# Graph attention, linear attention and mixture-of-experts layer over sorted edges

A Trainium2 kernel in raw Bass, and a series of changes to it. Each change is traced through the code, then its result is given.

The kernel sorts the edges on the vector engine, cuts them into groups of 256 and runs the groups through rings of eight buffers: `pool` gathers rows of `table_d`, and `pe` sums them through one-hot matmuls, which `dve` adds into `acc`. The linear attention branch is computed before the gathers, and `pool` adds its rows into `base`. After the groups `dve` and `act` form the ELU, the residual in `base`, a layer norm written to `acc` and a router that picks two experts for each row. `pool` scatters the normed rows, part by part, into slots of 128 rows in `slots_d`; `pe`, `act` and `dve` run one expert on each slot, `sp` stores the results in `expert_d`, and `pool` gathers them back for `merge`. The engines have separate instruction streams and are ordered only by counted semaphores.

## The inputs

The reference program's inputs, by name, type and shape:

~~~text
x: float32 [6250, 256]
src: int32 [206250]
dst: int32 [206250]
L0_gnn_W: float32 [256, 64]
L0_gnn_Wl: float32 [4, 64]
L0_gnn_Wr: float32 [4, 64]
L0_gnn_b: float32 [64]
L0_mix_t: float32 [4]
L0_mix_w_qkv: float32 [256, 384]
L0_mix_mem_kv: float32 [2, 4, 32, 4]
L0_mix_w_out: float32 [128, 256]
L0_mix_b_out: float32 [256]
L0_mix_g_out: float32 [256]
L0_mix_g_pre: float32 [256]
L0_ffn_router_w: float32 [8, 256]
L0_ffn_w1: float32 [8, 256, 256]
L0_ffn_b1: float32 [8, 256]
L0_ffn_w2: float32 [8, 256, 256]
L0_ffn_b2: float32 [8, 256]
~~~

## The kernel

This version passes the check below. Parts that the changes do not touch are left out, as marked.

~~~python
import concourse.bass as bass
from concourse import mybir
from contextlib import ExitStack
ALU = mybir.AluOpType
ACT = mybir.ActivationFunctionType
AX = mybir.AxisListType
F32 = mybir.dt.float32
I32 = mybir.dt.int32
U32 = mybir.dt.uint32
P = 128
LN_EPS = 1e-5
TINY = 1e-12
ROW_BITS = 7
NODE_BITS = 13
PAD_NODE = (1 << NODE_BITS) - 1
KEY_BASE = 0x20000000
def make_plan(levels):
    plan = []
    for k in range(1, ROW_BITS + 1):
        plan += [("plain", "A", k, j) for j in range(k - 1, -1, -1)]
    for k in range(ROW_BITS + 1, levels + 1):
        plan.append(("enter", "B", k, k - 1))
# ... lines 23 to 26 left out
def inner(x, w, part):
    v = x[:, part[0]:part[1], :].rearrange("p t (g b l) -> p (t g) b l", b=2, l=w)
    return v[:, :, 0, :], v[:, :, 1, :]
def directed(x, w, a, d, part):
    v = x[:, part[0]:part[1], :].rearrange("p t (g d a b l) -> p (t g) d a b l", d=2, a=a, b=2, l=w)
    return v[:, :, d, :, 0, :], v[:, :, d, :, 1, :]
# ... lines 33 to 58 left out
        def pick(x, d):
            v = x[:, 0:12, :].rearrange("p (q d b) m -> p q d b m", d=2, b=2)
            return v[:, :, d, 0, :], v[:, :, d, 1, :]
# ... lines 62 to 68 left out
def run(eng, n, unroll, head, body):
    end = head + (n - head) // unroll * unroll
    for i in range(head):
        body(i, i % unroll)
    if end > head:
        with eng.Fori(0, (end - head) // unroll) as turn:
            for u in range(unroll):
                body(turn * unroll + (head + u), (head + u) % unroll)
    for i in range(end, n):
        body(i, i % unroll)
def after(eng, sem, i, lag, per=1):
    if isinstance(i, int) and i < lag:
        return
    eng.wait_ge(sem, (i - lag + 1) * per)
def bcast(ap, axis, n):
    v = ap.unsqueeze(axis)
    shape = list(v.shape)
    shape[axis] = n
    return v.broadcast_to(shape)
def gps_layer(nc, x, src, dst, W, Wl, Wr, gnn_b, w_qkv, mem_kv, w_out, b_out, g_out, g_pre,
              router_w, w1, b1, w2, b2, out):
    N, D = x.shape
    E = src.shape[0]
    HD, C = Wl.shape
    _, MH, MD, MEM = mem_kv.shape
    HID = MH * MD
    NE, _, F = w1.shape
    T = -(-N // P)
    TAIL = N - (T - 1) * P
    SCALE = float(MD) ** -0.5
    KC = D // P
    TS = 7
    NS = T // TS
    PARTS = ((0, 2), (2, 5), (5, 7))
    SLOTS = [(2 * TS * P * (b - a) + NE * (P - 1)) // P for a, b in PARTS]
    SLOT0 = [sum(SLOTS[:p]) for p in range(len(PARTS))]
    NSLOT = sum(SLOTS)
    assert T == TS * NS and HID == P and D == HD * C and F == D
    BLK = P * P
    NB = -(-E // BLK)
    LEVELS = (NB * BLK - 1).bit_length()
    assert NB == 13 and LEVELS == 18 and N <= PAD_NODE
    FULL = (NB - 1) * BLK
    ROWS = (E - FULL) // P
    REST = E - FULL - ROWS * P
    HALVES = ((0, 8), (8, NB))
    GT = 2
    GE = GT * P
    RING = 8
    HOTS = 8
    NG = (E + T * (GE - 1)) // GE
    GW = C + HD
    RW = D + HD
    GC = -(-NG // P)
    assert RING % HOTS == 0 and NB * BLK - E >= GE
    plan = make_plan(LEVELS)
    enters = [(n, s) for n, s in enumerate(plan) if s[0] == "enter"]
    table_d = nc.dram_tensor("gather_table", (T * P, GW), F32).ap()
    sorted_d = nc.dram_tensor("sorted_edges", (NB * BLK * 2,), F32).ap()
    groups_d = nc.dram_tensor("group_table", (2, P * GC), I32).ap()
    bases_d = nc.dram_tensor("group_bases", (P * GC,), F32).ap()
    slots_d = [nc.dram_tensor(f"slot_rows{p}", (n * P, D), F32).ap() for p, n in enumerate(SLOTS)]
    expert_d = [nc.dram_tensor(f"expert_rows{p}", (n * P, D), F32).ap() for p, n in enumerate(SLOTS)]
    with ExitStack() as ctx:
        def sb(name, shape, dt=F32):
            return ctx.enter_context(nc.sbuf_tensor(name, shape, dt))
        def sem(name):
            return ctx.enter_context(nc.semaphore(name))
        ps = ctx.enter_context(nc.psum_tensor("ps", [P, 8, 512], F32))
# ... lines 138 to 143 left out
        sign7 = sb("sign7", [P, 1])
        eps_t = sb("eps_t", [P, 1])
        base = sb("base", [P, T, D])
        mv = sb("mv", [P, T, 2])
        rstd = sb("rstd", [P, T])
        rstd1 = sb("rstd1", [P, T])
        nmr = sb("nmr", [P, T])
        rsc = sb("rsc", [P, T])
        tmpT = sb("tmpT", [P, T])
        el_all = sb("el_all", [P, T, HD + 1])
        big = sb("big", [P, T * RW])
        kv = big[:, 0:T * 2 * HID].rearrange("p (t c) -> p t c", t=T)
        att = big[:, 0:T * D].rearrange("p (t c) -> p t c", t=T)
        acc = big[:, :].rearrange("p (t c) -> p t c", t=T)
        n_sort = NB * P
        A_Q, A_TB = 0, T * HID
        A_E = A_TB + T * GW
        A_K = A_E + 2 * n_sort
        A_END1 = A_K + 3 * n_sort
        A_W1, A_W2 = 0, NE * KC * F
        A_B = A_W2 + NE * KC * D
        A_F = A_B + 2 * NE * D
        A_END2 = max(A_F + TS * D + 18 * D, A_END1 + P * GC)
        A_G = A_K
# ... lines 168 to 179 left out
        low = arena[:, A_F:A_F + TS * D].rearrange("p (t c) -> p t c", t=TS)
        def pages(first, n):
            return [arena[:, A_F + (TS + first + i) * D:A_F + (TS + first + i + 1) * D] for i in range(n)]
        slot_y, hidT, slot_o, tokT = pages(0, 4), pages(4, 2), pages(6, 3), pages(9, 3)
# ... lines 184 to 194 left out
        CQ = GW + HD
# ... lines 196 to 226 left out
        DLAG, PLAG = 5, 1
        trow = sb("trow", [3, P * GC + RING], I32)
        kd = [sb(f"kd{i}", [P, GT, 2]) for i in range(RING)]
        def ring(start, n, width):
            return [arena[:, start + i * GT * width:start + (i + 1) * GT * width].rearrange("p (c w) -> p c w", c=GT) for i in range(n)]
# ... lines 232 to 303 left out
        s_acc = sem("s_acc")
        s_ew = sem("s_ew")
        s_pd = sem("s_pd")
        s_carry = sem("s_carry")
        s_carry_pool = sem("s_carry_pool")
        s_carry_sp = sem("s_carry_sp")
        s_fill = sem("s_fill")
        s_eexp = sem("s_eexp")
        s_sd = sem("s_sd")
        s_y = sem("s_y")
        s_yadd = sem("s_yadd")
        s_yTp = sem("s_yTp")
        s_yT = sem("s_yT")
# ... lines 317 to 335 left out
        at = {}
        def sl(i, n=1):
            return slice(i, i + n) if isinstance(i, int) else bass.ds(i, n)
        NW = 14
        FIRST = 1
        assert RING * GE <= FIRST * BLK
        EARLY = 30
        LATE = [(EARLY, 39), (39, T)]
        COUNTS = [0, 0, 13, 8, 12, 16]
        assert sum(COUNTS) == T
        CTX = [(0, 21), (21, T)]
        ROWS_AT = 6
        CHUNKS = [(0, 11), (11, 24), (24, 38), (38, T)]
        assert (LEVELS - ROW_BITS) == ROWS_AT + len(CHUNKS) + 1
        pd = [0]
        seen = {}
        def part_of(j):
            return max(p for p in range(len(PARTS)) if SLOT0[p] <= j)
        def stores_before(q, j):
            return 16 * len(range(q, j, len(slot_o)))
        LATE_ST = NS - 1
        AT = {"elu": 0, "x2": 1, "stats": 2, "sd": 3, "rstd": 4, "max": 5, "y": 5, "lexp": 6, "turn": 6, "top": 7, "copy": 7, "logits": 8,
              "add": 9, "max6": 16, "lexp6": 17, "top6": 18, "rank": 20, "slots": 21}
        MERGE = {}
        for t in range(PARTS[0][0] * TS, PARTS[0][1] * TS):
            MERGE[SLOT0[1] + 10 + 2 * t] = t
        for t in range(PARTS[1][0] * TS, PARTS[1][1] * TS):
            MERGE[SLOT0[2] + 9 + (t - PARTS[1][0] * TS) * 5 // 4] = t
        LAG = 4
        assert max(MERGE) < NSLOT + LAG and len(MERGE) == PARTS[1][1] * TS and NS == 7
        def merged_by(s):
            return [t for q, t in MERGE.items() if q == s - 3 and t % TS == TS - 1]
        def gathered(g, u):
            return (g - u) * (16 * GT // RING) + 16 * GT
        def loaded(g, u):
            return (g - u) * (16 // RING) + 16
        def blocks_of(eng, row, g):
            return nc.values_load_multi_w_load_instructions(
                trow[row:row + 1, sl(g, RING)], engines=[eng.engine], min_val=0, max_val=T - 1,
                skip_runtime_bounds_check_because="DVE clamps the block to T - 1 where it works the table out, and the rest of the row is zero")[1]
        def experts_of(eng, j):
            return nc.values_load_multi_w_load_instructions(
                expert[0:1, j:j + 8], engines=[eng.engine], min_val=0, max_val=NE - 1,
                skip_runtime_bounds_check_because="DVE clamps the expert to NE - 1 where it works the table out, and the rest of the row is zero")[1]
        @block.vector
        def _(dve):
            n = [0]
            def step(ins, name=None):
                ins.then_inc(s_step, 1)
                n[0] += 1
                if name:
                    at[name] = n[0]
                dve.wait_ge(s_step, n[0])
            dve.wait_ge(s_const, 5)
            step(dve.memset(eps_t[:, :], LN_EPS))
            step(dve.memset(ctxm[:, :], 0.0))
            step(dve.memset(before_j[:, :, :], 0.0), "nought")
            step(dve.tensor_copy(lane[:, :], lane_i[:, :]))
            step(dve.tensor_scalar(nthr[:, :], lane[:, 0:T], -float(P), 0.5, ALU.mult, ALU.add))
            step(dve.tensor_reduce(sign7[:, :], ident[:, :].rearrange("p (a b) -> p a b", b=2)[:, :, 1], AX.X, ALU.add))
            step(dve.tensor_scalar(sign7[:, :], sign7[:, :], 2.0, -1.0, ALU.mult, ALU.add))
            step(dve.memset(el_all[:, :, HD:HD + 1], 1e30), "const")
            dve.wait_ge(s_once, 1)
# ... lines 399 to 414 left out
                ins = dve.bn_aggr(mv[:, t, :], stats[:, t, :])
            step(ins, "mv")
            dve.wait_ge(s_aonce, 1)
            step(dve.reciprocal(rstd[:, :], tmpT[:, :]))
            step(dve.scalar_tensor_tensor(out=nmr[:, :], in0=mv[:, :, 0], scalar=-1.0, in1=rstd[:, :], op0=ALU.mult, op1=ALU.mult), "nmr")
            step(dve.tensor_scalar(rstd1[:, :], rstd[:, :], 1.0, None, ALU.add))
            step(dve.tensor_tensor(tmpT[:, :], mv[:, :, 1], rstd[:, :], ALU.mult))
            step(dve.tensor_tensor(tmpT[:, :], tmpT[:, :], rstd[:, :], ALU.mult), "norm2")
            dve.wait_ge(s_aonce, 2)
            step(dve.tensor_scalar(tmpT[:, :], tmpT[:, :], TINY, None, ALU.max))
            step(dve.reciprocal(rsc[:, :], tmpT[:, :]))
            step(dve.tensor_scalar(rsc[:, :], rsc[:, :], float(D) ** 0.5, None, ALU.mult), "rsc")
            q4 = q_all[:, :, :].rearrange("p t (h d) -> p (t h) d", h=MH)
            def attention(level, place):
# ... lines 429 to 433 left out
                if piece == (2, 1):
# ... lines 435 to 438 left out
                    step(dve.tensor_scalar(kmx[:, 2:3], kmx[:, 0:1], -1.0, None, ALU.mult), "nkmx")
                    dve.wait_ge(s_base, T)
                    step(dve.tensor_scalar(kdiag[:, :], ident[:, :], kmx[:, 0:1], None, ALU.mult), "kdiag")
                if piece == (2, 2):
# ... lines 443 to 582 left out
            def one_hot(g, u):
                dve.wait_ge(s_loc, g + 1)
                after(dve, s_agg, g, HOTS)
                dve.tensor_tensor(hot[u % HOTS][:, :, :], bcast(plane, 1, GT), bcast(loc[u % 2][:, :], 2, P), ALU.is_equal).then_inc(s_hot, 1)
            def weigh(g, u):
                par = u % 2
                dve.wait_ge(s_e, g + 1)
                e4 = bcast(pw, 3, C)
                x4 = bcast(gat[u][:, :, 0:C], 2, HD)
                dve.tensor_tensor(wx[par][:, :, 0:D].rearrange("p c (h d) -> p c h d", h=HD), x4, e4, ALU.mult).then_inc(s_wx, 1)
            def add_up(g, par, b):
                dve.wait_ge(s_agg, g + 1)
                if isinstance(g, int) and g == 0:
                    dve.wait_ge(s_zero, 2)
                after(dve, s_acc, g, 1)
                dve.tensor_tensor(acc[:, bass.ds(b, 1), :], ps[:, 4 + par:5 + par, 0:RW], acc[:, bass.ds(b, 1), :], ALU.add).then_inc(s_acc, 1)
            def group(g, u):
                now = g if isinstance(g, int) else NG // 2
                thinks = 2 <= now < NG + 2
                if u == 0:
                    home[0] = blocks_of(dve, 1, g)
                if thinks:
                    logit(g - 2, (u - 2) % RING, 0)
                if now < NG:
                    one_hot(g, u)
                if thinks:
                    logit(g - 2, (u - 2) % RING, 1)
                if 5 <= now < NG + 5:
                    add_up(g - 5, (u - 5) % 2, home[0][u])
                if thinks:
                    logit(g - 2, (u - 2) % RING, 2)
                if 3 <= now < NG + 3:
                    weigh(g - 3, (u - 3) % RING)
# ... lines 616 to 619 left out
            def did(ins, name=None):
                ins.then_inc(s_pd, 1)
                pd[0] += 1
                if name:
                    seen[name] = pd[0]
                dve.wait_ge(s_pd, pd[0])
            dn = [den[:, k_, :].rearrange("p (t h) -> p t h", t=TS) for k_ in range(2)]
            def tiles(st):
                return slice(st * TS, st * TS + TS)
            def average(st):
                rows = acc[:, tiles(st), :]
                heads = rows[:, :, 0:D].rearrange("p t (h d) -> p t h d", h=HD)
                did(dve.tensor_scalar(dn[0], rows[:, :, D:RW], TINY, None, ALU.max))
                did(dve.reciprocal(dn[1], dn[0]))
                did(dve.tensor_tensor(heads, heads, bcast(dn[1], 3, C), ALU.mult))
                did(dve.tensor_tensor(heads, heads, bcast(bcast(gnnb_t[:, :], 1, HD), 1, TS), ALU.add))
                did(dve.tensor_scalar(low, rows[:, :, 0:D], 0.0, None, ALU.min), ("neg", st))
            def elu(st):
                rows = acc[:, tiles(st), 0:D]
                dve.wait_ge(s_eexp, st + 1)
                did(dve.scalar_tensor_tensor(out=rows, in0=rows, scalar=0.0, in1=low, op0=ALU.max, op1=ALU.add), ("elu", st))
            def residual(st):
                x2 = base[:, tiles(st), :]
                did(dve.scalar_tensor_tensor(out=x2, in0=acc[:, tiles(st), 0:D], scalar=-1.0, in1=x2, op0=ALU.add, op1=ALU.add))
            def moments(st):
                for t in range(TS):
                    ins = dve.bn_stats(st2[:, t, :], base[:, st * TS + t, :])
                did(ins)
                for t in range(TS):
                    ins = dve.bn_aggr(mv2[:, st * TS + t, :], st2[:, t, :])
                did(ins, ("mv", st))
            def scales(st):
                r = tiles(st)
                dve.wait_ge(s_sd, st + 1)
                did(dve.reciprocal(ln2[:, 1, r], ln2[:, 0, r]))
                did(dve.tensor_scalar(ln2[:, 3, r], ln2[:, 1, r], 1.0, None, ALU.add))
                did(dve.scalar_tensor_tensor(out=ln2[:, 2, r], in0=mv2[:, r, 0], scalar=-1.0, in1=ln2[:, 1, r], op0=ALU.mult, op1=ALU.mult), ("nmr", st))
            r3 = [rt[:, k_, :].rearrange("p (t e) -> p t e", t=TS) for k_ in range(3)]
            logits = ps[:, 7, 0:TS * NE].rearrange("p (t e) -> p t e", t=TS)
            def most(st):
                dve.wait_ge(s_lg, (st + 1) * TS)
                did(dve.tensor_reduce(rs[:, 0, :], logits, AX.X, ALU.max))
                did(dve.tensor_tensor(r3[0], logits, bcast(rs[:, 0, :], 2, NE), ALU.subtract), ("lsub", st))
# ... lines 663 to 684 left out
            def ranks(p):
# ... lines 686 to 699 left out
                did(dve.tensor_tensor(count, upto[:, :, n_ - 1], total[:, :, 0], ALU.subtract))
                did(dve.tensor_scalar(count, count, float(P - 1), None, ALU.add))
                did(dve.tensor_copy(ints.bitcast(I32), count))
                did(dve.tensor_scalar(count.bitcast(I32), ints.bitcast(I32), ROW_BITS, None, ALU.logical_shift_right))
                did(dve.tensor_copy(need, count.bitcast(I32)))
                did(dve.tensor_tensor_scan(ends, ones[:, 0:NE], need, 0.0, ALU.mult, ALU.add))
                did(dve.tensor_tensor(first, ends, need, ALU.subtract))
                did(dve.scalar_tensor_tensor(out=first, in0=first, scalar=float(P), in1=total[:, :, 0], op0=ALU.mult, op1=ALU.subtract))
                did(dve.tensor_tensor(place, ps[:, 7, 0:w_].rearrange("p (t e) -> p t e", e=NE), total.rearrange("p e t -> p t e"), ALU.add), ("ranked", p))
                did(dve.tensor_tensor(place, place, bcast(first, 1, n_), ALU.add))
                for c in range(2):
                    did(dve.tensor_tensor(work, chosen[:, c, t0:t1, :], place, ALU.mult))
                    did(dve.tensor_reduce(slot_f[:, t0:t1, c], work, AX.X, ALU.add))
                did(dve.tensor_copy(slot_i[:, t0:t1, :], slot_f[:, t0:t1, :]), ("slots", p))
                n_ = SLOTS[p]
                passed = before_j[:, 0:n_, :]
                did(dve.tensor_tensor(passed, bcast(ends, 1, n_), bcast(lane[:, 0:n_], 2, NE), ALU.is_le))
                did(dve.tensor_reduce(work.rearrange("p t e -> p (t e)")[:, 0:n_], passed, AX.X, ALU.add))
                did(dve.tensor_scalar(work.rearrange("p t e -> p (t e)")[:, 0:n_], work.rearrange("p t e -> p (t e)")[:, 0:n_], float(NE - 1), None, ALU.min))
                did(dve.tensor_copy(expert[:, SLOT0[p]:SLOT0[p] + n_], work.rearrange("p t e -> p (t e)")[:, 0:n_]), ("experts", p))
            dve.wait_ge(s_fill, 16 * len(PARTS))
            did(dve.memset(expert[:, :], 0))
            average(0)
            for st in range(NS - 1):
                elu(st)
                residual(st)
                moments(st)
# ... lines 727 to 734 left out
            def add_b1(j, e):
                dve.wait_ge(s_h, j + 1)
                if j >= 2:
                    dve.wait_ge(s_gTp, j - 1)
                dve.tensor_tensor(hid[j % 2][:, :].unsqueeze(1), ps[:, 1 + j % 2:2 + j % 2, 0:D], b1_b[:, bass.ds(e, 1), :], ALU.add).then_inc(s_hb, 1)
            def add_b2(j, e):
                r = j % len(slot_o)
                dve.wait_ge(s_o, j + 1)
                if j >= len(slot_o):
                    dve.wait_ge(s_so[r], 16 * (j // len(slot_o)))
                dve.tensor_tensor(slot_o[r].unsqueeze(1), ps[:, 4 + j % 2:5 + j % 2, 0:D], b2_b[:, bass.ds(e, 1), :], ALU.add).then_inc(s_ob, 1)
            def merge(t):
                r = t % len(back)
                row = base[:, t, :]
                dve.wait_ge(s_yadd, t // TS + 1)
                dve.wait_ge(s_back[r], 32 * (t // len(back) + 1))
                did(dve.scalar_tensor_tensor(out=row, in0=back[r][:, 0, :], scalar=share[:, t, 0:1], in1=row, op0=ALU.mult, op1=ALU.add))
                dve.scalar_tensor_tensor(out=row, in0=back[r][:, 1, :], scalar=share[:, t, 1:2], in1=row, op0=ALU.mult, op1=ALU.add).then_inc(s_comb, 1)
            named = {}
            L = LATE_ST
# ... lines 755 to 807 left out
            def turn_x(i, u):
                pe.wait_ge(s_xn, i + 1)
                after(pe, s_xT, i, 2)
                for k in range(KC):
                    ins = pe.transpose(ps[:, 4 + u, k * P:k * P + P], xn[u][:, k * P:k * P + P], ident[:, :])
                ins.then_inc(s_xTp, 1)
            def project(i, u):
                pe.wait_ge(s_xT, i + 1)
                after(pe, s_kv, i, 2)
                for k in range(KC):
                    ins = pe.matmul(ps[:, 6 + u, 0:CQ + 3 * HID], xnT[u][:, k, :], wcat[:, k, :], start=(k == 0), stop=(k == KC - 1))
                ins.then_inc(s_proj, 1)
            def tile(i, u):
                turn_x(i, u)
                if not (isinstance(i, int) and i == 0):
                    project(i - 1, 1 - u)
            run(pe, EARLY, 2, 4, tile)
            def turn_q(t):
                if t >= 2:
                    pe.wait_ge(s_qT, t - 1)
                pe.transpose(ps[:, 6 + t % 2, 0:P], q_all[:, t, :], ident[:, :]).then_inc(s_qTp, 1)
            def mix(t):
                pe.wait_ge(s_qT, t + 1)
                if t >= 2:
                    pe.wait_ge(s_arow, t - 1)
                pe.matmul(ps[:, 4 + t % 2, 0:D], qT[t % 2], mixw[:, :], start=True, stop=False)
                pe.matmul(ps[:, 4 + t % 2, 0:D], ones[0:1, :], rows_b[0:1, 0, :], start=False, stop=True).then_inc(s_mixp, 1)
# ... lines 835 to 885 left out
            def turn_hot(g, u):
                par = u % 2
                pe.wait_ge(s_hot, g + 1)
                after(pe, s_hT, g, 2)
                for c in range(GT):
                    ins = pe.transpose(ps[:, par, c * P:c * P + P], hot[u % HOTS][:, c, :], ident[:, :])
                ins.then_inc(s_hTp, 1)
            def aggregate(g, u):
                par = u % 2
                pe.wait_ge(s_wx, g + 1)
                after(pe, s_acc, g, 2)
                for c in range(GT):
                    ins = pe.matmul(ps[:, 4 + par, 0:RW], hot[u % HOTS][:, c, :], wx[par][:, c, :], start=(c == 0), stop=(c == GT - 1))
                ins.then_inc(s_agg, 1)
# ... lines 900 to 908 left out
            def group(g, u):
                now = g if isinstance(g, int) else NG // 2
                if u == 0:
                    home[0] = blocks_of(pe, 2, g)
                if 4 <= now < NG + 4:
                    aggregate(g - 4, (u - 4) % RING)
                if 1 <= now < NG + 1:
                    spread_el(g - 1, (u - 1) % RING, home[0][u])
                if now < NG:
                    turn_hot(g, u)
# ... lines 919 to 921 left out
            def turn(t):
                pe.wait_ge(s_y, t + 1)
                if t:
                    pe.wait_ge(s_yT, t)
                for k in range(KC):
                    ins = pe.transpose(ps[:, 6, k * P:k * P + P], acc[:, t, k * P:k * P + P], ident[:, :])
                ins.then_inc(s_yTp, 1)
# ... lines 929 to 939 left out
            def count_up(p):
                pe.wait_ge(s_pd, seen[("taken", PARTS[p][1] - 1)])
                t0, t1 = PARTS[p][0] * TS, PARTS[p][1] * TS
                w_ = (t1 - t0) * NE
                rows = taken[:, t0:t1, :].rearrange("p t e -> p (t e)")
                pe.matmul(ps[:, 7, 0:w_], ltri[:, :], rows, start=True, stop=True)
                pe.matmul(ps[:, 7, 256:256 + w_], ones[:, :], rows, start=True, stop=True).then_inc(s_rank, 1)
# ... lines 947 to 963 left out
            def hidden(j, e):
                pe.wait_ge(s_sT, j + 1)
                if j >= 2:
                    pe.wait_ge(s_hb, j - 1)
                for k in range(KC):
                    ins = pe.matmul(ps[:, 1 + j % 2, 0:F], slot_T[j % 2][:, k, :], w1_s[:, bass.ds(e, 1), k, :].rearrange("p a f -> p (a f)"), start=(k == 0), stop=(k == KC - 1))
                ins.then_inc(s_h, 1)
# ... lines 971 to 1005 left out
        def _(act):
            act.wait_ge(s_step, at["mv"])
            act.activation(tmpT[:, :], mv[:, :, 1], ACT.Sqrt, bias=eps_t[:, 0:1]).then_inc(s_aonce, 1)
            act.wait_ge(s_step, at["norm2"])
            act.activation(tmpT[:, :], tmpT[:, :], ACT.Sqrt, scale=float(D)).then_inc(s_aonce, 1)
            act.wait_ge(s_step, at["rsc"])
            def normalise(i, u):
                after(act, s_xTp, i, 2)
                row = base[:, i, :] if isinstance(i, int) else base[:, sl(i), :].rearrange("p a c -> p (a c)")
                act.activation(xn[u][:, :], row, ACT.Identity, bias=nmr[:, sl(i)], scale=rstd[:, sl(i)]).then_inc(s_xn, 1)
                act.activation(row, row, ACT.Identity, bias=nmr[:, sl(i)], scale=rstd1[:, sl(i)]).then_inc(s_base, 1)
            def copy_xT(i, u):
                act.wait_ge(s_xTp, i + 1)
                after(act, s_proj, i, 2)
                act.activation(xnT[u][:, :, :], ps[:, 4 + u, 0:D].rearrange("p (k n) -> p k n", k=KC), ACT.Copy).then_inc(s_xT, 1)
            def store(i, u):
                act.wait_ge(s_proj, i + 1)
                proj = ps[:, 6 + u:7 + u, :]
                act.activation(tb[:, sl(i), :], proj[:, :, 0:GW], ACT.Copy)
                act.activation(el_all[:, sl(i), 0:HD], proj[:, :, GW:CQ], ACT.Copy)
                act.activation(q_all[:, sl(i), :], proj[:, :, CQ:CQ + HID], ACT.Copy, scale=rsc[:, sl(i)])
                act.activation(kv[:, sl(i), :], proj[:, :, CQ + HID:CQ + 3 * HID], ACT.Copy, scale=rsc[:, sl(i)]).then_inc(s_kv, 1)
            def tile(i, u):
                now = i if isinstance(i, int) else T // 2
# ... lines 1030 to 1036 left out
            def count_sources(blocks):
                for b in blocks:
                    if b:
                        act.wait_ge(s_cnt, b)
                    act.activation(junk, src_i, ACT.Sign, bias=nthr[:, b:b + 1], accum_out=cnt[:, b:b + 1]).then_inc(s_cnt, 1)
            def copy_qT(t):
                act.wait_ge(s_qTp, t + 1)
                if t >= 2:
                    act.wait_ge(s_mixp, t - 1)
                act.activation(qT[t % 2], ps[:, 6 + t % 2, 0:P], ACT.Copy).then_inc(s_qT, 1)
            def row(t):
                act.wait_ge(s_mixp, t + 1)
                act.activation(att[:, t, :], ps[:, 4 + t % 2, 0:D], ACT.Copy)
                if t:
                    act.wait_ge(s_arow, t)
                act.activation(sq[:, :], ps[:, 4 + t % 2, 0:D], ACT.Square, accum_out=ss[:, t:t + 1]).then_inc(s_arow, 1)
            def attention(piece):
# ... lines 1054 to 1057 left out
                if piece == 2:
                    act.wait_ge(s_step, at["nkmx"])
                    act.activation(mexp[:, :], mk_t[:, 0, :], ACT.Exp, bias=kmx[:, 2:3]).then_inc(s_aonce, 1)
                if piece == 3:
                    for c in range(NS):
                        act.wait_ge(s_ksub, c + 1)
                        kc = kv[:, TS * c:TS * c + TS, 0:HID]
                        act.activation(kc, kc, ACT.Exp).then_inc(s_kexp, 1)
                if piece == 4:
                    act.wait_ge(s_soft, 1)
# ... lines 1068 to 1096 left out
            for n_, (c0, c1) in enumerate(((0, kept), (kept, T * RW))):
                act.wait_ge(s_scaled, 3 * (len(CHUNKS) - 1 + n_))
                act.activation(big[:, c0:c1], ones[:, 0:1].broadcast_to([P, c1 - c0]), ACT.Copy, scale=0.0).then_inc(s_zero, 1)
            def load_expert(e):
                if e == 0:
# ... lines 1102 to 1105 left out
                if e == NE - 1:
                    act.wait_ge(s_srt, 16)
                    for rows, d in ((b1_b, b1), (b2_b, b2)):
                        act.dma_start(rows.rearrange("p e f -> p (e f)"), d.rearrange("e f -> (e f)").partition_broadcast(P)).then_inc(s_ew, 16)
            def weights(g, u):
                par = u % 2
# ... lines 1112 to 1115 left out
                act.activation(pw, z_in, ACT.Exp)
                act.activation(wx[par][:, :, D:RW], z_in, ACT.Exp).then_inc(s_e, 1)
            def copy_hot(g, u):
                par = u % 2
                act.wait_ge(s_hTp, g + 1)
                after(act, s_el, g, 2)
                act.activation(hotT[par][:, :, :], ps[:, par, 0:GT * P].rearrange("p (c n) -> p c n", c=GT), ACT.Copy).then_inc(s_hT, 1)
            def locate(g, u):
                act.wait_ge(s_kd[u], loaded(g, u))
                after(act, s_hot, g, 2)
                act.activation(loc[u % 2][:, :], kd[u][:, :, 0], ACT.Identity, bias=bases[:, sl(g)]).then_inc(s_loc, 1)
            def group(g, u):
                now = g if isinstance(g, int) else NG // 2
                if now < NG:
                    locate(g, u)
                if 1 <= now < NG + 1:
                    copy_hot(g - 1, (u - 1) % RING)
                if 3 <= now < NG + 3:
                    weights(g - 3, (u - 3) % RING)
                if isinstance(g, int) and g < NE:
                    load_expert(g)
            assert NE <= RING
            act.wait_ge(s_row, 64)
            run(act, NG, RING, RING, group)
            for g in range(NG, NG + 3):
                group(g, g % RING)
            def exp_low(st):
                act.wait_ge(s_pd, seen[("neg", st)])
                act.activation(low, low, ACT.Exp).then_inc(s_eexp, 1)
            def root(st):
                r = slice(st * TS, st * TS + TS)
                act.wait_ge(s_pd, seen[("mv", st)])
                act.activation(ln2[:, 0, r], mv2[:, r, 1], ACT.Sqrt, bias=eps_t[:, 0:1]).then_inc(s_sd, 1)
            def normal(t):
                act.wait_ge(s_pd, seen[("nmr", t // TS)])
                act.activation(acc[:, t, 0:D], base[:, t, :], ACT.Identity, bias=ln2[:, 2, t:t + 1], scale=ln2[:, 1, t:t + 1]).then_inc(s_y, 1)
            def copy_turned(t):
                act.wait_ge(s_yTp, t + 1)
                if t >= len(tokT):
                    act.wait_ge(s_lg, t - len(tokT) + 1)
                act.activation(tokT[t % len(tokT)], ps[:, 6, 0:D], ACT.Copy).then_inc(s_yT, 1)
            def plus_normal(t):
                if t % TS == 0:
                    act.wait_ge(s_y, t + TS)
                ins = act.activation(base[:, t, :], base[:, t, :], ACT.Identity, bias=ln2[:, 2, t:t + 1], scale=ln2[:, 3, t:t + 1])
                if t % TS == TS - 1:
                    ins.then_inc(s_yadd, 1)
            def exp_logits(st):
                act.wait_ge(s_pd, seen[("lsub", st)])
                act.activation(rt[:, 1, :], rt[:, 0, :], ACT.Exp).then_inc(s_lexp, 1)
            exp_low(0)
            for st in range(NS - 1):
# ... lines 1168 to 1177 left out
            def copy_slot(j):
                act.wait_ge(s_sTp, j + 1)
                if j >= 2:
                    act.wait_ge(s_h, j - 1)
                act.activation(slot_T[j % 2].rearrange("p k n -> p (k n)"), ps[:, 0, 0:D], ACT.Copy).then_inc(s_sT, 1)
            def gelu(j):
                act.wait_ge(s_hb, j + 1)
                act.activation(hid[j % 2][:, :], hid[j % 2][:, :], ACT.Gelu).then_inc(s_g, 1)
            def copy_hidden(j):
                act.wait_ge(s_gTp, j + 1)
                if j >= 2:
                    act.wait_ge(s_o, j - 1)
                act.activation(hidT[j % 2], ps[:, 3, 0:D], ACT.Copy).then_inc(s_gT, 1)
# ... lines 1191 to 1212 left out
        def _(pool):
            pool.memset(src_i[:, NB - 1, :], PAD_NODE).then_inc(s_pad, 1)
            pool.memset(dst_i[:, NB - 1, :], 0).then_inc(s_pad, 1)
            pool.memset(trow[:, :], 0).then_inc(s_pad, 1)
            pool.memset(base[:, T - 1, :], 0.0).then_inc(s_pad, 1)
            pool.memset(ident[:, :], 0.0).then_inc(s_pad, 1)
            pool.memset(ltri[:, :], 1.0).then_inc(s_pad, 1)
            pool.memset(ones[:, :], 1.0).then_inc(s_const, 1)
            pool.iota(lane_i[:, :], [[1, P]], base=0, channel_multiplier=0).then_inc(s_const, 1)
            pool.iota(row_i[:, :], [[1, 1]], base=0, channel_multiplier=GC).then_inc(s_const, 1)
            pool.wait_ge(s_pad, 6)
            pool.affine_select(out=ltri[:, :], in_=ltri[:, :], compare_op=ALU.is_gt, fill=0.0, base=0,
                               pattern=[[1, P]], channel_multiplier=-1).then_inc(s_const, 1)
            pool.affine_select(out=ident[:, :], in_=ident[:, :], compare_op=ALU.not_equal, fill=1.0, base=0,
                               pattern=[[-1, P]], channel_multiplier=1).then_inc(s_const, 1)
            pool.wait_ge(s_step, at["kmaxb"])
            for c in range(NS):
                kc = kv[:, TS * c:TS * c + TS, 0:HID]
                pool.tensor_tensor(kc, kc, bcast(kmaxb[:, :], 1, TS), ALU.subtract).then_inc(s_ksub, 1)
            q4 = q_all[:, :, :].rearrange("p t (h d) -> p (t h) d", h=MH)
            pool.wait_ge(s_step, at["qmax"])
            pool.tensor_tensor(q4, q4, bcast(qst[:, 0, :], 2, MD), ALU.subtract).then_inc(s_soft, 1)
            pool.wait_ge(s_step, at["qrec"])
            pool.tensor_tensor(q4, q4, bcast(qst[:, 1, :], 2, MD), ALU.mult).then_inc(s_soft, 1)
            for c, (t0, t1) in enumerate(CHUNKS):
                pool.wait_ge(s_step, at[f"scale{c}"])
                rows, n_ = att[:, t0:t1, :], t1 - t0
                pool.tensor_tensor(rows, rows, bcast(tmpT[:, t0:t1], 2, D), ALU.mult).then_inc(s_scaled, 1)
                pool.wait_ge(s_scaled, 3 * c + 1)
                pool.tensor_tensor(rows, rows, bcast(rows_b[:, 1, :], 1, n_), ALU.mult).then_inc(s_scaled, 1)
                pool.wait_ge(s_scaled, 3 * c + 2)
                pool.tensor_tensor(base[:, t0:t1, :], base[:, t0:t1, :], rows, ALU.add).then_inc(s_scaled, 1)
            pool.wait_ge(s_tab, 16)
            pool.wait_ge(s_step, at["pair"])
            def gather(g, u):
                pool.wait_ge(s_kd[u], loaded(g, u))
                after(pool, s_wx, g, RING)
                pool.sem_inc(s_carry_pool, 1)
                for c in range(GT):
                    pool.indirect_dma_start(gat[u][:, c, :], None, table_d,
                                            bass.IndirectOffsetOnAxis(ap=kd[u][:, c, 1:2].bitcast(I32), axis=0)).then_inc(s_gat[u], 16)
            run(pool, NG, RING, RING, gather)
            pool.wait_ge(s_fill, 16 * len(PARTS))
            for p, (a, b) in enumerate(PARTS):
                pool.wait_ge(s_pd, seen[("slots", p)])
                pool.wait_ge(s_y, b * TS)
                for t in range(a * TS, b * TS):
                    for c in range(2):
                        pool.indirect_dma_start(slots_d[p], bass.IndirectOffsetOnAxis(ap=slot_i[:, t, c:c + 1], axis=0),
                                                acc[:, t, 0:D], None).then_inc(s_scat[p], 16)
            pool.wait_ge(s_pd, seen[("elu", NS - 1)])
            for p, (a, b) in enumerate(PARTS):
                for q, r in enumerate(s_so):
                    pool.wait_ge(r, stores_before(q, SLOT0[p] + SLOTS[p]))
                for t in range(a * TS, b * TS):
                    r = t % len(back)
                    if t >= len(back):
                        pool.wait_ge(s_comb, t - len(back) + 1)
                    for c in range(2):
                        pool.indirect_dma_start(back[r][:, c, :], None, expert_d[p],
                                                bass.IndirectOffsetOnAxis(ap=slot_i[:, t, c:c + 1], axis=0)).then_inc(s_back[r], 16)
        @block.sync
        def _(sp):
            loads = [(wcat[:, k, 0:C], W[k * P:k * P + P, :]) for k in range(KC)]
            loads += [(wcat[:, k, CQ:], w_qkv[k * P:k * P + P, :]) for k in range(KC)]
            loads += [(wlr[0:HD, :], Wr), (wlr[HD:2 * HD, :], Wl), (rw_s[:, :], router_w), (wout_s[:, :], w_out)]
# ... lines 1279 to 1283 left out
            sp.dma_start(rows_b[:, 1, :], g_out.partition_broadcast(P)).then_inc(s_w, 16)
            sp.dma_start(gnnb_t[:, :], gnn_b.partition_broadcast(P)).then_inc(s_w, 16)
            sp.wait_ge(s_pad, 6)
            xm = x[0:(T - 1) * P, :].rearrange("(t p) c -> p t c", p=P)
            for c in range(4):
                sp.dma_start(base[:, 12 * c:12 * c + 12, :], xm[:, 12 * c:12 * c + 12, :]).then_inc(s_xl, 16)
            sp.dma_start(base[0:TAIL, T - 1, :], x[(T - 1) * P:N, :]).then_inc(s_xl, 16)
            for buf, d in ((src_i, src), (dst_i, dst)):
                sp.dma_start(buf[:, 0:NB - 1, :], d[0:FULL].rearrange("(t m l) -> m t l", m=P, l=P)).then_inc(s_edges, 16)
                sp.dma_start(buf[0:ROWS, NB - 1, :], d[FULL:FULL + ROWS * P].rearrange("(m l) -> m l", l=P)).then_inc(s_edges, 16)
                sp.dma_start(buf[ROWS:ROWS + 1, NB - 1, 0:REST], d[FULL + ROWS * P:E].rearrange("(m l) -> m l", m=1)).then_inc(s_edges, 16)
            nought = before_j.rearrange("p j e -> p (j e)")[:, 0:D]
            sp.wait_ge(s_step, at["nought"])
            for p, n_ in enumerate(SLOTS):
                sp.dma_start(slots_d[p].rearrange("(j p) c -> p j c", p=P), bcast(nought, 1, n_)).then_inc(s_fill, 16)
            sp.wait_ge(s_kv, T)
            sp.dma_start(table_d.rearrange("(t p) c -> p t c", p=P), tb).then_inc(s_tab, 16)
            sp.wait_ge(s_step, at["groups"])
            sp.dma_start(groups_d.rearrange("a (p c) -> p a c", c=GC), gout[:, :, :]).then_inc(s_gtd, 16)
            sp.dma_start(bases_d.rearrange("(p c) -> p c", c=GC), gsum[:, 3, :]).then_inc(s_gtd, 16)
            sp.wait_ge(s_gtd, 32)
# ... lines 1305 to 1308 left out
            in_d, in_s = sorted_d.rearrange("(t m c) -> m t c", m=P, c=2 * P), pair.rearrange("p t l c -> p t (l c)")
            sp.wait_ge(s_step, at["pair0"])
            sp.dma_start(in_d[:, 0:FIRST, :], in_s[:, 0:FIRST, :]).then_inc(s_first, 16)
            sp.wait_ge(s_first, 16)
            sp.wait_ge(s_row, 64)
            def load_group(g, u):
                if isinstance(g, int) and g == RING // 2:
                    sp.wait_ge(s_step, at["pair"])
                    sp.dma_start(in_d[:, FIRST:NB, :], in_s[:, FIRST:NB, :]).then_inc(s_srt, 16)
                if isinstance(g, int) and g == RING - 1:
# ... lines 1319 to 1324 left out
                sp.dma_start(kd[u][:, :, :].rearrange("p c a -> p (c a)"),
                             sorted_d[bass.ds(first, GE * 2)].rearrange("(p c) -> p c", p=P)).then_inc(s_kd[u], 16)
            run(sp, NG, RING, RING, load_group)
            stores = [0]
            def store_out(t0, t1):
                sp.wait_ge(s_comb, t1)
                if t1 < T:
                    rows = out[0:(T - 1) * P, :].rearrange("(t p) c -> p t c", p=P)
                    sp.dma_start(rows[:, t0:t1, :], base[:, t0:t1, :]).then_inc(s_out, 16)
                else:
                    assert t0 == T - 1
                    sp.dma_start(out[(T - 1) * P:N, :], base[0:TAIL, T - 1, :]).then_inc(s_out, 16)
                stores[0] += 1
            def load_slot(j):
                r = j % len(slot_y)
                if j in SLOT0:
                    p = SLOT0.index(j)
                    sp.wait_ge(s_scat[p], 32 * TS * (PARTS[p][1] - PARTS[p][0]))
                if j >= len(slot_y):
                    sp.wait_ge(s_sTp, j - len(slot_y) + 1)
                p = part_of(j)
                o = (j - SLOT0[p]) * P
                sp.dma_start(slot_y[r], slots_d[p][o:o + P, :]).then_inc(s_sy[r], 16)
            def store_slot(j):
                r = j % len(slot_o)
                sp.wait_ge(s_ob, j + 1)
                p = part_of(j)
                o = (j - SLOT0[p]) * P
                sp.dma_start(expert_d[p][o:o + P, :], slot_o[r]).then_inc(s_so[r], 16)
            for j in range(len(slot_y)):
                load_slot(j)
            for s in range(NSLOT + LAG):
                if s + len(slot_y) < NSLOT:
                    load_slot(s + len(slot_y))
                if 4 <= s < NSLOT + 4:
# ... lines 1360 to 1369 left out
_INS = ["x", "src", "dst", "L0_gnn_W", "L0_gnn_Wl", "L0_gnn_Wr", "L0_gnn_b", "L0_mix_w_qkv", "L0_mix_mem_kv", "L0_mix_w_out",
        "L0_mix_b_out", "L0_mix_g_out", "L0_mix_g_pre", "L0_ffn_router_w", "L0_ffn_w1", "L0_ffn_b1", "L0_ffn_w2", "L0_ffn_b2"]
_OUTS = [((6250, 256), "float32")]
def kernel(**inputs):
# ... lines 1374 to 1379 left out
    for name in _INS:
        a = _np.ascontiguousarray(inputs[name])
        arrays[f"in_{name}_dram"] = a
        args.append(nc.dram_tensor(f"in_{name}_dram", a.shape, _mybir.dt.from_np(a.dtype), kind="ExternalInput").ap())
    for i, (shape, dtype) in enumerate(_OUTS):
        dt = _mybir.dt.from_np(_np.dtype(dtype))
        args.append(nc.dram_tensor(f"out_{i}_dram", shape, dt, kind="ExternalOutput").ap())
# ... lines 1387 to 1390 left out
~~~

## The check

Each version is built for the chip and then run in the instruction-level simulator with its race detector on. The run must end, and the outputs must be finite and agree with the reference within bounds. A version can fail by a data race (a PSUM bank conflict among them), a semaphore race, a deadlock, NaN or inf, wrong values, a read of memory that it has not written, or a refusal by the build. The simulator fills memory that was never written with NaN and refuses most reads of bytes that still belong to an earlier tile.

## Change 1, to the kernel above

~~~diff
--- before.py
+++ after.py
@@ -127,8 +127,8 @@
     sorted_d = nc.dram_tensor("sorted_edges", (NB * BLK * 2,), F32).ap()
     groups_d = nc.dram_tensor("group_table", (2, P * GC), I32).ap()
     bases_d = nc.dram_tensor("group_bases", (P * GC,), F32).ap()
-    slots_d = [nc.dram_tensor(f"slot_rows{p}", (n * P, D), F32).ap() for p, n in enumerate(SLOTS)]
-    expert_d = [nc.dram_tensor(f"expert_rows{p}", (n * P, D), F32).ap() for p, n in enumerate(SLOTS)]
+    slots_d = nc.dram_tensor("slot_rows", (NSLOT * P, D), F32).ap()
+    expert_d = nc.dram_tensor("expert_rows", (NSLOT * P, D), F32).ap()
     with ExitStack() as ctx:
         def sb(name, shape, dt=F32):
             return ctx.enter_context(nc.sbuf_tensor(name, shape, dt))
@@ -703,7 +703,7 @@
                 did(dve.tensor_scalar(count.bitcast(I32), ints.bitcast(I32), ROW_BITS, None, ALU.logical_shift_right))
                 did(dve.tensor_copy(need, count.bitcast(I32)))
                 did(dve.tensor_tensor_scan(ends, ones[:, 0:NE], need, 0.0, ALU.mult, ALU.add))
-                did(dve.tensor_tensor(first, ends, need, ALU.subtract))
+                did(dve.scalar_tensor_tensor(out=first, in0=ends, scalar=float(SLOT0[p]), in1=need, op0=ALU.add, op1=ALU.subtract))
                 did(dve.scalar_tensor_tensor(out=first, in0=first, scalar=float(P), in1=total[:, :, 0], op0=ALU.mult, op1=ALU.subtract))
                 did(dve.tensor_tensor(place, ps[:, 7, 0:w_].rearrange("p (t e) -> p t e", e=NE), total.rearrange("p e t -> p t e"), ALU.add), ("ranked", p))
                 did(dve.tensor_tensor(place, place, bcast(first, 1, n_), ALU.add))
@@ -717,7 +717,7 @@
                 did(dve.tensor_reduce(work.rearrange("p t e -> p (t e)")[:, 0:n_], passed, AX.X, ALU.add))
                 did(dve.tensor_scalar(work.rearrange("p t e -> p (t e)")[:, 0:n_], work.rearrange("p t e -> p (t e)")[:, 0:n_], float(NE - 1), None, ALU.min))
                 did(dve.tensor_copy(expert[:, SLOT0[p]:SLOT0[p] + n_], work.rearrange("p t e -> p (t e)")[:, 0:n_]), ("experts", p))
-            dve.wait_ge(s_fill, 16 * len(PARTS))
+            dve.wait_ge(s_fill, 16 * -(-NSLOT // 17))
             did(dve.memset(expert[:, :], 0))
             average(0)
             for st in range(NS - 1):
@@ -1252,13 +1252,12 @@
                     pool.indirect_dma_start(gat[u][:, c, :], None, table_d,
                                             bass.IndirectOffsetOnAxis(ap=kd[u][:, c, 1:2].bitcast(I32), axis=0)).then_inc(s_gat[u], 16)
             run(pool, NG, RING, RING, gather)
-            pool.wait_ge(s_fill, 16 * len(PARTS))
             for p, (a, b) in enumerate(PARTS):
                 pool.wait_ge(s_pd, seen[("slots", p)])
                 pool.wait_ge(s_y, b * TS)
                 for t in range(a * TS, b * TS):
                     for c in range(2):
-                        pool.indirect_dma_start(slots_d[p], bass.IndirectOffsetOnAxis(ap=slot_i[:, t, c:c + 1], axis=0),
+                        pool.indirect_dma_start(slots_d, bass.IndirectOffsetOnAxis(ap=slot_i[:, t, c:c + 1], axis=0),
                                                 acc[:, t, 0:D], None).then_inc(s_scat[p], 16)
             pool.wait_ge(s_pd, seen[("elu", NS - 1)])
             for p, (a, b) in enumerate(PARTS):
@@ -1269,7 +1268,7 @@
                     if t >= len(back):
                         pool.wait_ge(s_comb, t - len(back) + 1)
                     for c in range(2):
-                        pool.indirect_dma_start(back[r][:, c, :], None, expert_d[p],
+                        pool.indirect_dma_start(back[r][:, c, :], None, expert_d,
                                                 bass.IndirectOffsetOnAxis(ap=slot_i[:, t, c:c + 1], axis=0)).then_inc(s_back[r], 16)
         @block.sync
         def _(sp):
@@ -1294,8 +1293,9 @@
                 sp.dma_start(buf[ROWS:ROWS + 1, NB - 1, 0:REST], d[FULL + ROWS * P:E].rearrange("(m l) -> m l", m=1)).then_inc(s_edges, 16)
             nought = before_j.rearrange("p j e -> p (j e)")[:, 0:D]
             sp.wait_ge(s_step, at["nought"])
-            for p, n_ in enumerate(SLOTS):
-                sp.dma_start(slots_d[p].rearrange("(j p) c -> p j c", p=P), bcast(nought, 1, n_)).then_inc(s_fill, 16)
+            for j in range(0, NSLOT, 17):
+                n_ = min(17, NSLOT - j)
+                sp.dma_start(slots_d[j * P:(j + n_) * P, :].rearrange("(j p) c -> p j c", p=P), bcast(nought, 1, n_)).then_inc(s_fill, 16)
             sp.wait_ge(s_kv, T)
             sp.dma_start(table_d.rearrange("(t p) c -> p t c", p=P), tb).then_inc(s_tab, 16)
             sp.wait_ge(s_step, at["groups"])
@@ -1342,15 +1342,11 @@
                     sp.wait_ge(s_scat[p], 32 * TS * (PARTS[p][1] - PARTS[p][0]))
                 if j >= len(slot_y):
                     sp.wait_ge(s_sTp, j - len(slot_y) + 1)
-                p = part_of(j)
-                o = (j - SLOT0[p]) * P
-                sp.dma_start(slot_y[r], slots_d[p][o:o + P, :]).then_inc(s_sy[r], 16)
+                sp.dma_start(slot_y[r], slots_d[j * P:j * P + P, :]).then_inc(s_sy[r], 16)
             def store_slot(j):
                 r = j % len(slot_o)
                 sp.wait_ge(s_ob, j + 1)
-                p = part_of(j)
-                o = (j - SLOT0[p]) * P
-                sp.dma_start(expert_d[p][o:o + P, :], slot_o[r]).then_inc(s_so[r], 16)
+                sp.dma_start(expert_d[j * P:j * P + P, :], slot_o[r]).then_inc(s_so[r], 16)
             for j in range(len(slot_y)):
                 load_slot(j)
             for s in range(NSLOT + LAG):
~~~

The per-part DRAM tensors become one `slots_d` and one `expert_d` with `SLOT0[p]` added into `first`, the zero fill goes in pieces of 17 slots, and `pool` drops its own wait on `s_fill`. Two things are to be checked: whether every fill has landed before `pool` scatters into `slots_d`, and whether the values in `slot_i` name the rows that `load_slot` and `store_slot` address for each part.

`range(0, NSLOT, 17)` issues `-(-NSLOT // 17)` fills, which are disjoint and cover every slot. Each adds 16 to `s_fill`, and `dve` waits for the sum. The Trainium skill ("DMA: Bandwidth & Descriptors") states that only the full count means that all data landed. The wait stands before the memset of `expert`, the first step counted in `s_pd`. `pool` waits for `seen[("slots", p)]`, a later count of that chain, so every fill has landed before a scatter is issued.

`first` is now `(ends - need + SLOT0[p]) * P - total[:, :, 0]`, so `place`, and with it `slot_i`, rises by `SLOT0[p] * P`. `load_slot` and `store_slot` address row `j * P`, which is the old offset plus `SLOT0[p] * P`, and the gathers from `expert_d` use the same `slot_i`. `ends` is unchanged, so `expert` is too. One part's needs sum to at most `SLOTS[p]`, which keeps the parts' rows disjoint. `NE` is at most 8, so rows end at 119 * 128 = 15232 at most, exact in fp32.

Verdict: it passes the check.

Result: the version passed the check.

## Change 2, to the kernel above

~~~diff
--- before.py
+++ after.py
@@ -147,6 +147,7 @@
         mv = sb("mv", [P, T, 2])
         rstd = sb("rstd", [P, T])
         rstd1 = sb("rstd1", [P, T])
+        nmr1 = sb("nmr1", [P, T])
         nmr = sb("nmr", [P, T])
         rsc = sb("rsc", [P, T])
         tmpT = sb("tmpT", [P, T])
@@ -358,11 +359,13 @@
               "add": 9, "max6": 16, "lexp6": 17, "top6": 18, "rank": 20, "slots": 21}
         MERGE = {}
         for t in range(PARTS[0][0] * TS, PARTS[0][1] * TS):
-            MERGE[SLOT0[1] + 10 + 2 * t] = t
+            MERGE[SLOT0[1] + 27 + t * 3 // 2] = t
         for t in range(PARTS[1][0] * TS, PARTS[1][1] * TS):
             MERGE[SLOT0[2] + 9 + (t - PARTS[1][0] * TS) * 5 // 4] = t
         LAG = 4
         assert max(MERGE) < NSLOT + LAG and len(MERGE) == PARTS[1][1] * TS and NS == 7
+        def pace(p, n):
+            return (0, n * 7 // 10, SLOTS[0] - 5 + n)[p]
         def merged_by(s):
             return [t for q, t in MERGE.items() if q == s - 3 and t % TS == TS - 1]
         def gathered(g, u):
@@ -418,6 +421,7 @@
             step(dve.reciprocal(rstd[:, :], tmpT[:, :]))
             step(dve.scalar_tensor_tensor(out=nmr[:, :], in0=mv[:, :, 0], scalar=-1.0, in1=rstd[:, :], op0=ALU.mult, op1=ALU.mult), "nmr")
             step(dve.tensor_scalar(rstd1[:, :], rstd[:, :], 1.0, None, ALU.add))
+            step(dve.tensor_scalar(nmr1[:, :], nmr[:, :], -1.0, None, ALU.add))
             step(dve.tensor_tensor(tmpT[:, :], mv[:, :, 1], rstd[:, :], ALU.mult))
             step(dve.tensor_tensor(tmpT[:, :], tmpT[:, :], rstd[:, :], ALU.mult), "norm2")
             dve.wait_ge(s_aonce, 2)
@@ -632,15 +636,13 @@
                 did(dve.tensor_scalar(dn[0], rows[:, :, D:RW], TINY, None, ALU.max))
                 did(dve.reciprocal(dn[1], dn[0]))
                 did(dve.tensor_tensor(heads, heads, bcast(dn[1], 3, C), ALU.mult))
-                did(dve.tensor_tensor(heads, heads, bcast(bcast(gnnb_t[:, :], 1, HD), 1, TS), ALU.add))
-                did(dve.tensor_scalar(low, rows[:, :, 0:D], 0.0, None, ALU.min), ("neg", st))
+                did(dve.tensor_tensor(heads, heads, bcast(bcast(gnnb_t[:, :], 1, HD), 1, TS), ALU.add), ("avg", st))
             def elu(st):
-                rows = acc[:, tiles(st), 0:D]
                 dve.wait_ge(s_eexp, st + 1)
-                did(dve.scalar_tensor_tensor(out=rows, in0=rows, scalar=0.0, in1=low, op0=ALU.max, op1=ALU.add), ("elu", st))
+                did(dve.scalar_tensor_tensor(out=low, in0=low, scalar=1.0, in1=base[:, tiles(st), :], op0=ALU.min, op1=ALU.add))
             def residual(st):
                 x2 = base[:, tiles(st), :]
-                did(dve.scalar_tensor_tensor(out=x2, in0=acc[:, tiles(st), 0:D], scalar=-1.0, in1=x2, op0=ALU.add, op1=ALU.add))
+                did(dve.scalar_tensor_tensor(out=x2, in0=acc[:, tiles(st), 0:D], scalar=0.0, in1=low, op0=ALU.max, op1=ALU.add), ("x2", st))
             def moments(st):
                 for t in range(TS):
                     ins = dve.bn_stats(st2[:, t, :], base[:, st * TS + t, :])
@@ -1013,7 +1015,7 @@
                 after(act, s_xTp, i, 2)
                 row = base[:, i, :] if isinstance(i, int) else base[:, sl(i), :].rearrange("p a c -> p (a c)")
                 act.activation(xn[u][:, :], row, ACT.Identity, bias=nmr[:, sl(i)], scale=rstd[:, sl(i)]).then_inc(s_xn, 1)
-                act.activation(row, row, ACT.Identity, bias=nmr[:, sl(i)], scale=rstd1[:, sl(i)]).then_inc(s_base, 1)
+                act.activation(row, row, ACT.Identity, bias=nmr1[:, sl(i)], scale=rstd1[:, sl(i)]).then_inc(s_base, 1)
             def copy_xT(i, u):
                 act.wait_ge(s_xTp, i + 1)
                 after(act, s_proj, i, 2)
@@ -1140,8 +1142,10 @@
             for g in range(NG, NG + 3):
                 group(g, g % RING)
             def exp_low(st):
-                act.wait_ge(s_pd, seen[("neg", st)])
-                act.activation(low, low, ACT.Exp).then_inc(s_eexp, 1)
+                act.wait_ge(s_pd, seen[("avg", st)])
+                if st:
+                    act.wait_ge(s_pd, seen[("x2", st - 1)])
+                act.activation(low, acc[:, st * TS:st * TS + TS, 0:D], ACT.Exp).then_inc(s_eexp, 1)
             def root(st):
                 r = slice(st * TS, st * TS + TS)
                 act.wait_ge(s_pd, seen[("mv", st)])
@@ -1258,9 +1262,12 @@
                 pool.wait_ge(s_y, b * TS)
                 for t in range(a * TS, b * TS):
                     for c in range(2):
+                        begun = pace(p, 2 * (t - a * TS) + c)
+                        if begun:
+                            pool.wait_ge(s_sTp, begun)
                         pool.indirect_dma_start(slots_d[p], bass.IndirectOffsetOnAxis(ap=slot_i[:, t, c:c + 1], axis=0),
                                                 acc[:, t, 0:D], None).then_inc(s_scat[p], 16)
-            pool.wait_ge(s_pd, seen[("elu", NS - 1)])
+            pool.wait_ge(s_pd, seen[("x2", NS - 1)])
             for p, (a, b) in enumerate(PARTS):
                 for q, r in enumerate(s_so):
                     pool.wait_ge(r, stores_before(q, SLOT0[p] + SLOTS[p]))
~~~

The ELU's minus one moves into `base` through `nmr1`, `exp_low` reads `acc` directly into `low`, and `pool` paces its scatters by `s_sTp` while the first part's merges are respaced. Two things are to be checked: whether every count from `pace` can be reached without a scatter that is still held back, and whether `elu` and `residual` together leave the same sum in `base`.

`SLOTS[0]` is (3584 + 127 NE) // 128 = 27 + NE, and `SLOTS[1]` is 41 + NE. For part 0 `pace` gives 0, so its 28 scatters bring `s_scat[0]` to the 448 that `load_slot(0)` awaits. For part 1 the count rises to 41 * 7 // 10 = 28, which part 0's slots supply, since `sp` loads them all before it waits on `s_scat[1]`. For part 2 it rises to `SLOTS[0]` + 22, which takes 22 slots of part 1, whose scatters all stand earlier in `pool`. `dve` waits for `pool`'s return gathers only in `merge`, and the first key of `MERGE` is `SLOTS[0]` + 27, past that count. No count depends on a scatter held behind it.

`nmr1` is `nmr` minus 1 and is written before `at["rsc"]`, so `base` starts one lower. With a in `acc`, `elu` leaves min(exp(a), 1) + `base` in `low`, and `residual` adds max(a, 0): the ELU plus the old `base`. `exp_low` rewrites `low` only after `("x2", st - 1)`, the last read, and `pool`'s closing wait moves to `("x2", NS - 1)` accordingly.

Verdict: it passes the check.

Result: the version passed the check.

## Change 3, to the kernel above

~~~diff
--- before.py
+++ after.py
@@ -717,7 +717,6 @@
                 did(dve.tensor_reduce(work.rearrange("p t e -> p (t e)")[:, 0:n_], passed, AX.X, ALU.add))
                 did(dve.tensor_scalar(work.rearrange("p t e -> p (t e)")[:, 0:n_], work.rearrange("p t e -> p (t e)")[:, 0:n_], float(NE - 1), None, ALU.min))
                 did(dve.tensor_copy(expert[:, SLOT0[p]:SLOT0[p] + n_], work.rearrange("p t e -> p (t e)")[:, 0:n_]), ("experts", p))
-            dve.wait_ge(s_fill, 16 * len(PARTS))
             did(dve.memset(expert[:, :], 0))
             average(0)
             for st in range(NS - 1):
@@ -1252,7 +1251,6 @@
                     pool.indirect_dma_start(gat[u][:, c, :], None, table_d,
                                             bass.IndirectOffsetOnAxis(ap=kd[u][:, c, 1:2].bitcast(I32), axis=0)).then_inc(s_gat[u], 16)
             run(pool, NG, RING, RING, gather)
-            pool.wait_ge(s_fill, 16 * len(PARTS))
             for p, (a, b) in enumerate(PARTS):
                 pool.wait_ge(s_pd, seen[("slots", p)])
                 pool.wait_ge(s_y, b * TS)
~~~

Both waits on `s_fill` are removed, the one in `dve` before `expert` is cleared and the one in `pool` before the scatters. Two things are to be checked: whether the zero fills that read `before_j` have finished before `ranks` writes `passed` there, and whether each fill of `slots_d` has landed before `pool` scatters rows into the same tensor.

Each fill is issued from `sp` with 128 partitions outermost on both sides, so it runs on all 16 DMA engines. `load_group` issues the loads of `kd[u]` from `sp` later, also over 128 partitions. The Trainium skill ("DMA: Bandwidth & Descriptors") states that an engine consumes a ring's descriptors in order and that its semaphore increment lands only after every earlier write from that engine. A full 16 on `s_kd[u]` therefore means that the fills are written, and so that `before_j` has been read. `act` waits for it in `locate`, ahead of `exp_low(0)`. On `dve`, `elu(0)` waits for `s_eexp`, and only `average(0)` and the memset of `expert` stand between the deleted wait and it, so `ranks` writes `passed` after the fills' reads.

The store to `table_d` follows the fills on `sp`, again with 128 partitions outermost. `pool.wait_ge(s_tab, 16)` stands before the gathers, which precede the scatters. Its full 16 takes one increment from each engine, each behind that engine's fill writes, so `slots_d` is filled before any scatter.

Verdict: it passes the check.

Result: the version passed the check.

## Change 4, on top of change 2

~~~diff
--- before.py
+++ after.py
@@ -1015,7 +1015,7 @@
                 after(act, s_xTp, i, 2)
                 row = base[:, i, :] if isinstance(i, int) else base[:, sl(i), :].rearrange("p a c -> p (a c)")
                 act.activation(xn[u][:, :], row, ACT.Identity, bias=nmr[:, sl(i)], scale=rstd[:, sl(i)]).then_inc(s_xn, 1)
-                act.activation(row, row, ACT.Identity, bias=nmr1[:, sl(i)], scale=rstd1[:, sl(i)]).then_inc(s_base, 1)
+                act.activation(row, row, ACT.Identity, bias=nmr[:, sl(i)], scale=rstd1[:, sl(i)]).then_inc(s_base, 1)
             def copy_xT(i, u):
                 act.wait_ge(s_xTp, i + 1)
                 after(act, s_proj, i, 2)
~~~

The activation in `normalise` that rewrites `row` of `base` takes its bias from `nmr` in place of `nmr1`. Two things are to be checked: whether the wait for `at["rsc"]` covers the step that writes the bias now read, and whether `base` holds the constant that `elu` and `residual` count on when they form the ELU sum.

`nmr` is written by the step named "nmr", which precedes "rsc" on `dve`, and `step` waits for each count before the next instruction. `act.wait_ge(s_step, at["rsc"])` stands before `normalise`, so the bias now read is complete. `nmr1` is still written, but nothing reads it.

`row` now becomes x * (rstd + 1) + nmr, one more than in the version it starts from, and `pool` only adds the attention rows to it. `elu` leaves min(exp(a), 1) + `base` in `low`, and `residual` adds max(a, 0). For a above 0 that is a + 1, otherwise exp(a): the ELU plus one. The minus one stood only in `nmr1`, so `base` ends as b + 1, where b is the right value.

`moments` then finds the mean m + 1 and the same variance, so `normal`, the router and the experts are unchanged. `plus_normal` forms (b + 1)(1 + r) - (m + 1) r = b (1 + r) - m r + 1. `merge` adds expert rows on top, so each of the 6250 by 256 outputs is too large by 1.

Verdict: it gives wrong values.

Result: the version gave wrong values.

~~~text
output 0 (6250, 256): relative error 3.030e-01 (under 2e-2 is asked for); farthest at (3387, 149): -9.12248706817627 for -10.122530937194824
~~~

## Change 5, on top of change 1

~~~diff
--- before.py
+++ after.py
@@ -717,7 +717,6 @@
                 did(dve.tensor_reduce(work.rearrange("p t e -> p (t e)")[:, 0:n_], passed, AX.X, ALU.add))
                 did(dve.tensor_scalar(work.rearrange("p t e -> p (t e)")[:, 0:n_], work.rearrange("p t e -> p (t e)")[:, 0:n_], float(NE - 1), None, ALU.min))
                 did(dve.tensor_copy(expert[:, SLOT0[p]:SLOT0[p] + n_], work.rearrange("p t e -> p (t e)")[:, 0:n_]), ("experts", p))
-            dve.wait_ge(s_fill, 16 * -(-NSLOT // 17))
             did(dve.memset(expert[:, :], 0))
             average(0)
             for st in range(NS - 1):
@@ -1252,6 +1251,7 @@
                     pool.indirect_dma_start(gat[u][:, c, :], None, table_d,
                                             bass.IndirectOffsetOnAxis(ap=kd[u][:, c, 1:2].bitcast(I32), axis=0)).then_inc(s_gat[u], 16)
             run(pool, NG, RING, RING, gather)
+            pool.wait_ge(s_fill, 16 * -(-NSLOT // 17))
             for p, (a, b) in enumerate(PARTS):
                 pool.wait_ge(s_pd, seen[("slots", p)])
                 pool.wait_ge(s_y, b * TS)
~~~

The wait on `s_fill` moves from `dve`, where it stood before `expert` is cleared, to `pool`, where it now follows the gathers and precedes the scatters. Two things are to be checked: whether every fill of `slots_d` has landed before the first scatter into it, and whether the fills have finished reading `before_j` before `ranks` writes `passed` over it.

`sp` issues `-(-NSLOT // 17)` fills, each adding 16 to `s_fill`, and `pool` waits for 16 times that number after `run(pool, NG, RING, RING, gather)`. The first scatter into `slots_d` is a later instruction of the same stream. The fills stand behind waits for `s_pad` and `at["nought"]`, which early steps of `pool` and `dve` raise, so the count arrives without any scatter, and at the full sum every fill has landed.

`dve` now has no wait on `s_fill`, and `pool`'s wait does not hold `ranks` back. The loads of `kd[u]` in `load_group` follow the fills on `sp`. Both have 128 partitions outermost, hence 16 engines. The Trainium skill ("DMA: Bandwidth & Descriptors") states that an engine's semaphore increment lands only after every earlier write from that engine, so a full 16 on `s_kd[u]` shows the fills written and `before_j` read. `act` waits for that in `locate` before it issues `exp_low(0)`, which raises `s_eexp`. `elu(0)` waits for `s_eexp`, and `ranks` comes after `elu(0)` in `dve`'s stream, so `passed` is written after the last read of the zeros.

Verdict: it passes the check.

Result: the version passed the check.

## Change 6, on top of change 2

~~~diff
--- before.py
+++ after.py
@@ -421,7 +421,6 @@
             step(dve.reciprocal(rstd[:, :], tmpT[:, :]))
             step(dve.scalar_tensor_tensor(out=nmr[:, :], in0=mv[:, :, 0], scalar=-1.0, in1=rstd[:, :], op0=ALU.mult, op1=ALU.mult), "nmr")
             step(dve.tensor_scalar(rstd1[:, :], rstd[:, :], 1.0, None, ALU.add))
-            step(dve.tensor_scalar(nmr1[:, :], nmr[:, :], -1.0, None, ALU.add))
             step(dve.tensor_tensor(tmpT[:, :], mv[:, :, 1], rstd[:, :], ALU.mult))
             step(dve.tensor_tensor(tmpT[:, :], tmpT[:, :], rstd[:, :], ALU.mult), "norm2")
             dve.wait_ge(s_aonce, 2)
~~~

The `dve` step that computes `nmr1` from `nmr` is deleted, while the buffer and the activation in `normalise` that takes it as bias stay. Two things are to be checked: whether the `s_step` counts recorded in `at` still match the steps that other engines wait for, and whether `nmr1` has been written by the time `normalise` reads it.

`step` adds one to `n[0]`, records the name if there is one, and makes `dve` wait for that same number. The deleted step had no name. Without it `at["norm2"]`, `at["rsc"]` and every later entry are one lower, and the increments that reach them are one fewer as well. The other engines wait on `at[...]`, so their waits still match and `act` passes `at["rsc"]` as intended. `nmr`, `rstd` and `rstd1` are still written before it.

`nmr1` is allocated by `sb("nmr1", [P, T])`, and the deleted step was its only writer. In the first call of `normalise` the activation into `xn[u]` reads `nmr` and `rstd`, both written. The next activation rewrites `row` with `bias=nmr1[:, sl(i)]`, a column that holds only the NaN of memory never written.

The read of `nmr1` by this activation breaks the check. On a chip the bias would be whatever bytes SBUF held there, and they would go through `base` into the output.

Verdict: it reads memory that it has not written, or goes out of bounds.

Result: the version read memory that it had not written, or went out of bounds.

~~~text
RuntimeError: Attempt to read data for sbuf tensor nmr1 (id: 18) accessed memory that's uninitialized
~~~

## Change 7, on top of change 1

~~~diff
--- before.py
+++ after.py
@@ -307,7 +307,6 @@
         s_carry = sem("s_carry")
         s_carry_pool = sem("s_carry_pool")
         s_carry_sp = sem("s_carry_sp")
-        s_fill = sem("s_fill")
         s_eexp = sem("s_eexp")
         s_sd = sem("s_sd")
         s_y = sem("s_y")
@@ -389,7 +388,6 @@
             dve.wait_ge(s_const, 5)
             step(dve.memset(eps_t[:, :], LN_EPS))
             step(dve.memset(ctxm[:, :], 0.0))
-            step(dve.memset(before_j[:, :, :], 0.0), "nought")
             step(dve.tensor_copy(lane[:, :], lane_i[:, :]))
             step(dve.tensor_scalar(nthr[:, :], lane[:, 0:T], -float(P), 0.5, ALU.mult, ALU.add))
             step(dve.tensor_reduce(sign7[:, :], ident[:, :].rearrange("p (a b) -> p a b", b=2)[:, :, 1], AX.X, ALU.add))
@@ -717,7 +715,6 @@
                 did(dve.tensor_reduce(work.rearrange("p t e -> p (t e)")[:, 0:n_], passed, AX.X, ALU.add))
                 did(dve.tensor_scalar(work.rearrange("p t e -> p (t e)")[:, 0:n_], work.rearrange("p t e -> p (t e)")[:, 0:n_], float(NE - 1), None, ALU.min))
                 did(dve.tensor_copy(expert[:, SLOT0[p]:SLOT0[p] + n_], work.rearrange("p t e -> p (t e)")[:, 0:n_]), ("experts", p))
-            dve.wait_ge(s_fill, 16 * -(-NSLOT // 17))
             did(dve.memset(expert[:, :], 0))
             average(0)
             for st in range(NS - 1):
@@ -1291,11 +1288,6 @@
                 sp.dma_start(buf[:, 0:NB - 1, :], d[0:FULL].rearrange("(t m l) -> m t l", m=P, l=P)).then_inc(s_edges, 16)
                 sp.dma_start(buf[0:ROWS, NB - 1, :], d[FULL:FULL + ROWS * P].rearrange("(m l) -> m l", l=P)).then_inc(s_edges, 16)
                 sp.dma_start(buf[ROWS:ROWS + 1, NB - 1, 0:REST], d[FULL + ROWS * P:E].rearrange("(m l) -> m l", m=1)).then_inc(s_edges, 16)
-            nought = before_j.rearrange("p j e -> p (j e)")[:, 0:D]
-            sp.wait_ge(s_step, at["nought"])
-            for j in range(0, NSLOT, 17):
-                n_ = min(17, NSLOT - j)
-                sp.dma_start(slots_d[j * P:(j + n_) * P, :].rearrange("(j p) c -> p j c", p=P), bcast(nought, 1, n_)).then_inc(s_fill, 16)
             sp.wait_ge(s_kv, T)
             sp.dma_start(table_d.rearrange("(t p) c -> p t c", p=P), tb).then_inc(s_tab, 16)
             sp.wait_ge(s_step, at["groups"])
~~~

The zero fill of `slots_d` is removed altogether, with its semaphore `s_fill`, the wait on it in `dve` and the memset of `before_j` that supplied the zeros. Two things are to be checked: whether every row of `slots_d` that `load_slot` reads has been written by then, and whether every part of `before_j` that is read has first been written by `ranks`.

Part 0 has 14 tiles, and `pool` scatters each twice, 128 rows at a time: 28 * 128 = 3584 rows. Its region has `SLOTS[0]` = (3584 + 127 NE) // 128 = 27 + NE slots. Each row has two chosen experts, so `NE` is at least 2 and at least (NE - 1) * 128 rows of the region receive no scatter. They pad each expert's rows up to whole slots of 128, or lie in slots left over. `load_slot` runs for every `j` below `NSLOT` and copies all 128 rows of a slot. Its wait for 448 on `s_scat[0]` proves only that the scattered rows have landed. With the fill gone nothing writes the others, so a load from `slot_rows` takes in NaN for the padding rows.

`passed` is `before_j[:, 0:n_, :]`; the `is_le` instruction writes all of it before the `tensor_reduce` reads the same range, and `nought` is gone, so that place holds.

On a chip the padding rows hold what DRAM held. No gather from `expert_d` names them, so ordinary finite leftovers would not reach the output.

Verdict: it produces NaN or inf.

Result: the version produced NaN or inf.

~~~text
NonfiniteError: slot_rows has 14848 nan elements, 45.3125%
~~~
